# A change to a kernel

A Trainium2 kernel in raw Bass. Each change is traced through the code before it is run; then its result is given, and at the end why.

## The inputs

From the reference program:

~~~python
kernel_name = 'mk_xattn_ffn_d2_seqx_r4_33d37f'
~~~

The reference program's inputs, by name, type and shape:

~~~text
x: float32 [8, 256, 256]
ctx_1024: float32 [8, 256, 256]
L0_xattn_ln1_w: float32 [256]
L0_xattn_ln1_b: float32 [256]
L0_xattn_ln2_w: float32 [256]
L0_xattn_ln2_b: float32 [256]
L0_xattn_Wq: float32 [256, 1024]
L0_xattn_Wkv: float32 [256, 2048]
L0_xattn_Wo: float32 [1024, 256]
L0_ffn_w_router: float32 [16, 256]
L0_ffn_gate_up_proj: float32 [16, 256, 1024]
L0_ffn_down_proj: float32 [16, 512, 256]
L0_ffn_w_gate: float32 [512, 256]
L0_ffn_w_up: float32 [512, 256]
L0_ffn_w_down: float32 [256, 512]
L1_xattn_Wq: float32 [256, 256]
L1_xattn_bq: float32 [256]
L1_xattn_Wk: float32 [256, 256]
L1_xattn_bk: float32 [256]
L1_xattn_Wv: float32 [256, 256]
L1_xattn_bv: float32 [256]
L1_xattn_Wo: float32 [256, 256]
L1_xattn_bo: float32 [256]
L1_ffn_gate_w: float32 [8, 256]
L1_ffn_w_gate: float32 [8, 1024, 256]
L1_ffn_w_up: float32 [8, 1024, 256]
L1_ffn_w_down: float32 [8, 256, 1024]
~~~

## The kernel

This version passes the check below. Parts that the changes do not touch are left out, as marked.

~~~python
import math
from contextlib import ExitStack
import concourse.bass as bass
from concourse import mybir
F32 = mybir.dt.float32
F32R = mybir.dt.float32r
BF16 = mybir.dt.bfloat16
I32 = mybir.dt.int32
U32 = mybir.dt.uint32
ALU = mybir.AluOpType
ACT = mybir.ActivationFunctionType
AX = mybir.AxisListType
P = 128
EPS = 1e-5
# ... lines 15 to 18 left out
        self.eng, self.sem, self.n = eng, sem, 0
# ... lines 20 to 26 left out
def wait(eng, sem, value):
    if not isinstance(value, int) or value > 0:
        eng.wait_ge(sem, value)
# ... lines 30 to 42 left out
def attend_latents(nc, g, io):
    NB, S, D, KC = g.NB, g.S, g.D, g.KC
    N = 2 * S
    NC = N // P
    DH = 64
    PAIRS, GROUPS = 8, 4
    INNER = PAIRS * P
    QSCALE = 1.0 / DH ** 0.5
    with ExitStack() as ctx:
        def sb(name, shape, dt=F32):
            return ctx.enter_context(nc.sbuf_tensor(name, shape, dt))
        def psum(name, shape):
            return ctx.enter_context(nc.psum_tensor(name, shape, F32))
        def sem(name):
            return ctx.enter_context(nc.semaphore(name))
        ctx_in, lat, xn = sb("a_ctx_in", [P, 2, D]), sb("a_lat", [P, 2, D]), sb("a_xn", [P, 4, D])
        stats, mv, rstd = sb("a_stats", [P, 6, 6]), sb("a_mv", [P, 6, 2]), sb("a_rstd", [P, 6])
        var, tmp, guess = sb("a_var", [P, 4]), sb("a_tmp", [P, 4]), sb("a_guess", [P, 4], I32)
        affine, zeros = sb("a_affine", [P, 4, KC]), sb("a_zeros", [P, D])
        full = sb("a_full", [P, KC, N])
# ... lines 63 to 69 stand in the diff
        q_hh = [sb(f"a_q_hh{i}", [P, 2, S], F32R) for i in range(2)]
        q_l = [sb(f"a_q_l{i}", [P, 2, S], F32R) for i in range(2)]
        halves = [slice(0, DH), slice(DH, P)]
# ... lines 73 to 78 stand in the diff
        o_h, o_l = sb("a_o_h", [P, PAIRS, S], F32R), sb("a_o_l", [P, PAIRS, S], F32R)
        scores = [psum(f"a_s{i}", [P, N]) for i in range(2)]
        turned_p = [psum(f"a_t{i}", [P, NC, P]) for i in range(2)]
        out_p, k_p, v_p = psum("a_out_p", [P, 2, S]), psum("a_k_p", [P, N]), psum("a_v_p", [P, 2, 2 * P])
        q_p = psum("a_q_p", [P, N])
        loaded, const_in, zeroed, stored = sem("a_loaded"), sem("a_const_in"), sem("a_zeroed"), sem("a_stored")
        w_in = [sem(f"a_w_in{i}") for i in range(2)]
        wh_set, w_ready, ident_set, chain = sem("a_wh_set"), sem("a_w_ready"), sem("a_ident_set"), sem("a_chain")
        normed, inputs_turned, filled = sem("a_normed"), sem("a_inputs_turned"), sem("a_filled")
# ... lines 88 to 94 left out
        y_done, added = sem("a_y_done"), sem("a_added")
# ... lines 96 to 105 left out
        with nc.Block() as block:
            @block.sync
            def _(sp):
# ... lines 109 to 128 left out
                for i, name in enumerate(("L0_xattn_ln1_w", "L0_xattn_ln1_b", "L0_xattn_ln2_w", "L0_xattn_ln2_b")):
                    sp.dma_start(affine[:, i, :], io[name]).then_inc(const_in, 16)
# ... lines 131 to 133 left out
                for i in range(2, PIECES + OUT_PIECES):
                    load_piece(i)
# ... lines 136 to 144 stand in the diff
                    pool.wait_ge(kvh_set, KC * b + kc + 1)
                    pool.tensor_tensor(kvT_l[bp][:, kc, :], full[:, kc, :], kvT_h[bp][:, kc, :],
                                       ALU.subtract).then_inc(kvl_set, 1)
                def low_o(b, r):
                    pool.wait_ge(oh_set, PAIRS * b + r + 1)
                    pool.tensor_tensor(o_l[:, r, :], o_full[r % 4][:, :], o_h[:, r, :], ALU.subtract).then_inc(ol_set, 1)
# ... lines 151 to 163 left out
                def step(b, bp, first, last):
                    for r in range(PAIRS):
                        if r in (5, 6) and last < 2:
                            low_kv(b + 1, 1 - bp, r - 5)
                        if r >= 2:
                            low_o(b, r - 2)
                        elif not first:
                            low_o(b - 1, PAIRS + r - 2)
# ... lines 172 to 226 left out
                def turn(b, r, j):
                    s = PAIRS * b + r
                    pe.wait_ge(exp_set, 4 * s + j + 1)
                    wait(pe, odd_set if j % 2 else even_set, 2 * s + j // 2)
                    for c in range(NC):
                        ins = pe.transpose(turned_p[j % 2][:, c, :], probs[j][:, c * P:(c + 1) * P], g.ident[:, :])
                    ins.then_inc(t_done, 1)
# ... lines 234 to 396 left out
                high_o(NB - 1, PAIRS - 2)
                high_o(NB - 1, PAIRS - 1)
# ... lines 399 to 405 stand in the diff
                    link(dve.tensor_scalar(guess[:, 0:n], guess[:, 0:n], -1, 0x5f3759df, ALU.mult, ALU.add))
                def newton(n, src, dst, half):
# ... lines 408 to 413 left out
                def prepare(b, part):
# ... lines 415 to 452 left out
                    elif part == 18:
# ... lines 454 to 456 left out
                        ins.then_inc(normed, 1)
                def fill(b, kc):
                    dve.wait_ge(inputs_turned, KC * b + kc + 1)
                    wait(dve, kvl_set, KC * (b - 1) + kc + 1)
                    for which in range(2):
                        at = slice(which * S, (which + 1) * S)
# ... lines 463 to 468 stand in the diff
                        ins = dve.scalar_tensor_tensor(q_l[r % 2][half, h, :], q_p[half, 0:S], QSCALE,
                                                       q_hh[r % 2][half, h, :], ALU.mult, ALU.subtract)
# ... lines 471 to 491 left out
                def set_out(b, r):
# ... lines 493 to 495 left out
                    dve.tensor_copy(inverse_T[:, :], out_p[:, 1, :]).then_inc(invT_set, 1)
                    dve.wait_ge(invT_set, s + 1)
# ... lines 498 to 509 stand in the diff
                        if prev:
                            invert(*prev)
# ... lines 512 to 540 left out
                batches(dve, NB, step)
                invert(NB - 1, PAIRS - 1)
# ... lines 543 to 548 stand in the diff
            return [ctx.enter_context(nc.sbuf_tensor(f"{name}_{what}{i}", shape, dt)) for i in range(2)]
        def sem(what):
            return ctx.enter_context(nc.semaphore(f"{name}_{what}"))
        self.g = g
        NT = g.NT
        def of_tiles(what, shape):
            return ctx.enter_context(nc.sbuf_tensor(f"{name}_{what}", shape, F32))
        self.stats, self.mv = of_tiles("stats", [P, NT, 6]), of_tiles("mv", [P, NT, 2])
        self.std, self.rstd, self.tmp = of_tiles("std", [P, NT]), of_tiles("rstd", [P, NT]), of_tiles("tmp", [P, NT])
        self.xn = sb("xn", [P, 2, g.D], F32)
        self.full = sb("full", [P, g.KC, g.S], F32)
        self.have_var, self.have_std, self.normed = sem("have_var"), sem("have_std"), sem("normed")
        self.turned, self.filled = sem("turned"), sem("filled")
        self.high, self.low, self.chain = sem("high"), sem("low"), sem("chain")
# ... lines 563 to 572 left out
    def root(self, act):
        act.wait_ge(self.have_var, 1)
        act.activation(self.std[:, :], self.mv[:, :, 1], ACT.Sqrt, bias=self.g.eps[:, 0:1]).then_inc(self.have_std, 1)
    def apply(self, dve, b, par):
        wait(dve, self.turned, b - 1)
        for t in range(2):
            ins = dve.tensor_scalar(self.xn[par][:, t, :], self.g.x[:, bass.ds(2 * b + t, 1), :],
                                    self.mv[:, bass.ds(2 * b + t, 1), 0:1], self.rstd[:, bass.ds(2 * b + t, 1)],
                                    ALU.subtract, ALU.mult)
        ins.then_inc(self.normed, 1)
    def turn(self, pe, b, par):
        pe.wait_ge(self.normed, b + 1)
        wait(pe, self.filled, b - 1)
        for kc in range(self.g.KC):
            for t in range(2):
                ins = pe.transpose(self.ps[par][:, kc, t * P:(t + 1) * P],
                                   self.xn[par][:, t, kc * P:(kc + 1) * P], self.g.ident[:, :])
        ins.then_inc(self.turned, 1)
    def fill(self, dve, b, par):
        dve.wait_ge(self.turned, b + 1)
        dve.tensor_copy(self.full[par][:, :, :], self.ps[par][:, :, :]).then_inc(self.filled, 1)
    def take_high(self, act, b, par):
        act.wait_ge(self.filled, b + 1)
        act.activation(self.g.xT_h[:, :, bass.ds(b * self.g.S, self.g.S)], self.full[par][:, :, :],
                       ACT.Copy).then_inc(self.high, 1)
    def take_low(self, pool, b, par):
        at = bass.ds(b * self.g.S, self.g.S)
        pool.wait_ge(self.high, b + 1)
        pool.tensor_tensor(self.g.xT_l[:, :, at], self.full[par][:, :, :], self.g.xT_h[:, :, at],
                           ALU.subtract).then_inc(self.low, 1)
def batches(eng, NB, step):
    def body(i, first, last):
# ... lines 605 to 693 stand in the diff
            return ctx.enter_context(nc.sbuf_tensor(name, shape, dt))
        def psum(name, shape):
            return ctx.enter_context(nc.psum_tensor(name, shape, F32))
        def sem(name):
            return ctx.enter_context(nc.semaphore(name))
        top, score = sb("r_top", [P, NT]), sb("r_score", [P, NT])
        order, first = sb("r_order", [P, E]), sb("r_first", [P, NT])
        hot, hot_b = sb("r_hot", [P, NT, E]), sb("r_hot_b", [P, NT, E], BF16)
        before_w, ones_w = sb("r_before_w", [P, P], BF16), sb("r_ones_w", [P, P], BF16)
        within, sums = sb("r_within", [P, NT, E]), [sb(f"r_sums{i}", [P, NT, E]) for i in range(2)]
# ... lines 704 to 712 left out
        rows, rowsT = [sb(f"e_rows{i}", [P, D]) for i in range(AHEAD)], [sb(f"e_rowsT{i}", [P, KC, P]) for i in range(2)]
        w_in, w_out = [sb(f"e_w_in{i}", [P, KC, 2 * F]) for i in range(AHEAD)], [sb(f"e_w_out{i}", [P, FC, D]) for i in range(AHEAD)]
        e_silu, e_hidden = [sb(f"e_silu{i}", [P, FC, P]) for i in range(2)], [sb(f"e_hidden{i}", [P, FC, P]) for i in range(2)]
        result = [sb(f"e_result{i}", [P, D]) for i in range(2)]
        stats, mv = sb("g_stats", [P, TILES, 6]), sb("g_mv", [P, TILES, 2])
# ... lines 718 to 731 stand in the diff
        high, low, summed, added = sem("s_high"), sem("s_low"), sem("s_summed"), sem("s_added")
# ... lines 733 to 737 left out
        stored = [sem(f"e_stored{i}") for i in range(2)]
        routed = [sem(f"g_routed{i}") for i in range(GROUPS)]
        rstd_set, normed = sem("g_rstd_set"), sem("g_normed")
        turned, xh_set, xl_set = sem("g_turned"), sem("g_xh_set"), sem("g_xl_set")
        raw_in, raw_set, wh_set, wl_set = sem("g_raw_in"), sem("g_raw_set"), sem("g_wh_set"), sem("g_wl_set")
# ... lines 743 to 746 left out
        with nc.Block() as block:
            @block.sync
            def _(sp):
                def load_weights(j):
# ... lines 751 to 753 left out
                    sp.dma_start(w_in[q][:, :, :], in_dram[:, bass.ds(expert, 1), :, :]).then_inc(w_in_in[q], 16)
                    wait(sp, e_summed, j - AHEAD + 1)
                    sp.dma_start(w_out[q][:, :, :], out_dram[:, bass.ds(expert, 1), :, :]).then_inc(w_out_in[q], 16)
# ... lines 757 to 764 stand in the diff
                sp.dma_start(g.bias_o[:, :], io["L1_xattn_bo"].partition_broadcast(P)).then_inc(raw_in, 16)
                sp.wait_ge(blocks_set, 1)
                load_weights(0)
                sp.wait_ge(hidden_set, FC * EARLY - 4)
                load_weights(1)
                sp.wait_ge(scattered, 16 * NT)
                for j in range(AHEAD):
                    load_rows(j)
                sp.wait_ge(hidden_set, FC * EARLY)
                load_weights(2)
                for j in range(AHEAD, BLOCKS):
                    load_rows(j)
# ... lines 777 to 782 stand in the diff
                          allow_small_or_imprecise_dtypes=True).then_inc(const_set, 1)
# ... lines 784 to 788 left out
                for t in range(NT):
                    pool.wait_ge(scaled, t + 1)
                    pool.indirect_dma_start(g.rows_in[:, :], bass.IndirectOffsetOnAxis(ap=g.row_of[:, t:t + 1], axis=0),
# ... lines 792 to 798 stand in the diff
                for par in range(2):
                    pool.wait_ge(stored[par], 16 * len(range(par, BLOCKS, 2)))
                for t in range(NT):
                    if t < TILES * EARLY:
                        pool.wait_ge(added, t // TILES + 1)
# ... lines 804 to 809 left out
            def _(pe):
# ... lines 811 to 819 left out
                def down(grp):
                    pe.wait_ge(low, FC * (grp + 1))
                    wait(pe, added, grp)
                    passes = [(h, w, c) for c in range(FC)
                              for h, w in ((hid_h, sw_h), (hid_h, sw_l), (hid_l, sw_h))]
                    for t in range(TILES):
                        for k, (h, w, c) in enumerate(passes):
# ... lines 827 to 837 stand in the diff
                    pe.wait_ge(hot_set, 1)
# ... lines 839 to 861 left out
                def turn_sums(b):
                    pe.wait_ge(normed, b + 1)
                    wait(pe, xl_set, b - 1)
                    for kc in range(KC):
                        for t in range(2):
# ... lines 867 to 875 stand in the diff
                turn_rows(0)
# ... lines 877 to 886 left out
                contract(BLOCKS - 1)
# ... lines 888 to 894 stand in the diff
            @block.scalar
            def _(act):
# ... lines 897 to 904 left out
                def weigh_rows(tiles):
                    for t in tiles:
                        act.activation(g.xn[:, t, :], g.xn[:, t, :], ACT.Copy, scale=score[:, t:t + 1]).then_inc(scaled, 1)
# ... lines 908 to 911 left out
                def apply(b):
                    grp = b // 2
                    act.wait_ge(rstd_set, grp + 1)
                    wait(act, turned, b - 1)
                    for t in range(2):
                        i = b % 2 * 2 + t
                        ins = act.activation(xn[b % 2][:, t, :], g.x[:, 2 * b + t, :], ACT.Identity,
                                             bias=shift[grp % 2][:, i:i + 1], scale=rstd[grp % 2][:, i:i + 1])
                    ins.then_inc(normed, 1)
# ... lines 921 to 941 stand in the diff
                    act.activation(e_silu[j % 2][:, :, :], gate_ps[j % 2][:, :].rearrange("p (c t) -> p c t", t=P),
# ... lines 943 to 956 left out
            def _(dve):
# ... lines 958 to 960 left out
                def along(ap, n):
                    return ap.unsqueeze(2).to_broadcast([P, ap.shape[-1], n])
                def running(bufs, at, n):
                    src, k = 0, 1
                    while k < n:
# ... lines 966 to 968 left out
                        src, k = 1 - src, 2 * k
                    return bufs[src]
# ... lines 971 to 979 stand in the diff
                        link(dve.tensor_tensor(hot[:, :, :], hot[:, :, :], along(first[:, :], E), ALU.is_equal))
                        dve.tensor_copy(hot_b[:, :, :], hot[:, :, :]).then_inc(hot_set, 1)
# ... lines 982 to 1004 left out
                    elif part == 4:
                        link(dve.tensor_tensor(past[:, :, :], along(block_start[:, :], E), over(end[:, :], BLOCKS), ALU.is_ge))
                        link(dve.tensor_reduce(block_f[:, :], past[:, :, :], AX.X, ALU.add))
                        link(dve.tensor_scalar(block_f[:, :], block_f[:, :], float(E - 1), None, ALU.min))
# ... lines 1009 to 1017 stand in the diff
                    dve.tensor_tensor(hidden[n % 2][:, :], up_ps[n % 2][:, :], silu[n % 2][:, :], ALU.mult).then_inc(hidden_set, 1)
# ... lines 1019 to 1024 stand in the diff
                        dve.wait_ge(routed[grp], 16 * TILES)
                    for i in range(2):
                        at = slice(grp * TILES + 2 * i, grp * TILES + 2 * i + 2)
                        ins = dve.tensor_tensor(g.x[:, at, :], g.x[:, at, :], sum_ps[i][:, :, :], ALU.add)
                    ins.then_inc(added, 1)
# ... lines 1030 to 1033 left out
                def normalise(grp):
# ... lines 1035 to 1049 left out
                    for _ in range(3):
# ... lines 1051 to 1054 left out
                        src = dst
                    dve.scalar_tensor_tensor(shift[grp % 2][:, :], mv[:, :, 0], -1.0, dst, ALU.mult, ALU.mult).then_inc(rstd_set, 1)
                def low_x(b):
# ... lines 1058 to 1069 stand in the diff
                add(EARLY - 1)
                set_rowsT(0)
# ... lines 1072 to 1084 left out
                normalise(1)
                for b in range(NB):
                    low_x(b)
                    grp = b // 2 + 2
                    if b % 2 and grp < GROUPS:
                        if grp == GROUPS - 1:
                            add(grp)
                        normalise(grp)
def attend_context(nc, g, io):
    NB, S, D, KC = g.NB, g.S, g.D, g.KC
    HEADS, DH, PAD = 16, 16, 32
    FOUR, STEPS, PER = 4, 8, P // DH
    with ExitStack() as ctx:
        def sb(name, shape, dt=F32):
            return ctx.enter_context(nc.sbuf_tensor(name, shape, dt))
        def psum(name, shape):
            return ctx.enter_context(nc.psum_tensor(name, shape, F32))
        def sem(name):
            return ctx.enter_context(nc.semaphore(name))
# ... lines 1104 to 1123 left out
        ctx_in, zeroed, chain, mask_set = sem("h_ctx_in"), sem("h_zeroed"), sem("h_chain"), sem("h_mask_set")
# ... lines 1125 to 1131 left out
        y_done, added, biased = sem("h_y_done"), sem("h_added"), sem("h_biased")
# ... lines 1133 to 1135 left out
            def _(sp):
                for b in range(NB):
                    wait(sp, ctxl_set, b)
                    sp.dma_start(ctx_raw[:, :, :], ctx_dram[:, :, b * S:(b + 1) * S]).then_inc(ctx_in, 16)
# ... lines 1140 to 1420 left out
def norm_and_gate(nc, g, io):
    NB, S, KC, E = g.NB, g.S, g.KC, g.E2
    with ExitStack() as ctx:
        def sem(name):
            return ctx.enter_context(nc.semaphore(name))
        gate = ctx.enter_context(nc.sbuf_tensor("k_gate", [P, KC, E], F32))
        logit_ps = [ctx.enter_context(nc.psum_tensor(f"k_logit{i}", [P, 2, E], F32)) for i in range(2)]
        gate_in, logit_done, logit_set, kept = sem("k_gate_in"), sem("k_logit_done"), sem("k_logit_set"), sem("k_kept")
        stored = sem("k_stored")
        norm = Norm(ctx, nc, g, "k")
# ... lines 1431 to 1433 left out
            def _(sp):
                sp.dma_start(gate[:, :, :], io["L1_ffn_gate_w_T"].rearrange("(c p) e -> p c e", p=P)).then_inc(gate_in, 16)
                sp.dma_start(io["out"].rearrange("b (t p) d -> p (b t) d", p=P), g.x[:, :, :]).then_inc(stored, 16)
                for b in range(NB):
                    sp.wait_ge(kept, b + 1)
                    sp.dma_start(xn_rows[:, b, :, :], g.xn[:, 2 * b:2 * b + 2, :]).then_inc(stored, 16)
                sp.wait_ge(stored, 16 * NB + 16)
            @block.scalar
            def _(act):
                def take_logits(b, par):
                    act.wait_ge(logit_done, b + 1)
                    act.activation(g.logits2[:, :, bass.ds(b, 1), :].rearrange("p t b e -> p t (b e)"),
                                   logit_ps[par][:, :, :], ACT.Copy).then_inc(logit_set, 1)
                def step(b, par, first, last):
                    act.wait_ge(norm.normed, b + 1)
                    act.activation(g.xn[:, bass.ds(2 * b, 2), :], norm.xn[par][:, :, :], ACT.Copy).then_inc(kept, 1)
                    if not first:
                        take_logits(b - 1, 1 - par)
                norm.root(act)
                batches(act, NB, step)
                take_logits(NB - 1, 1)
# ... lines 1455 to 1464 left out
                def step(b, par, first, last):
                    norm.turn(pe, b, par)
                    if not first:
                        route(b - 1, 1 - par)
# ... lines 1469 to 1474 left out
                def fill(b, par):
                    wait(dve, logit_done, b - 1)
                    norm.fill(dve, b, par)
                def step(b, par, first, last):
                    wait(dve, kept, b - 1)
                    norm.apply(dve, b, par)
                    if not first:
                        fill(b - 1, 1 - par)
# ... lines 1483 to 1502 left out
def choose_and_run(nc, g, io):
    NB, S, D, KC, E, SLOTS = g.NB, g.S, g.D, g.KC, g.E2, g.SLOTS
    ROWS = NB * E
    CHUNKS = g.I // P
    N = NB * SLOTS
    TILES = N // P
    W = 2 * KC * P + D
    RAWS = 4
    with ExitStack() as ctx:
        def sb(name, shape, dt=F32):
            return ctx.enter_context(nc.sbuf_tensor(name, shape, dt))
        def psum(name, shape):
            return ctx.enter_context(nc.psum_tensor(name, shape, F32))
        def sem(name):
            return ctx.enter_context(nc.semaphore(name))
# ... lines 1518 to 1527 left out
        rows = sb("n_rows", [P, TILES, D])
        xin_h, xin_l = [sb(f"n_xin_h{i}", [P, KC, N], F32R) for i in range(2)], [sb(f"n_xin_l{i}", [P, KC, N], F32R) for i in range(2)]
        raw = [sb(f"n_raw{i}", [P, W]) for i in range(RAWS)]
# ... lines 1531 to 1536 left out
        sum_ps = [psum(f"n_sum{i}", [P, 2, D]) for i in range(TILES // 2)]
# ... lines 1538 to 1541 left out
        listed, chain = sem("t_listed"), sem("t_chain")
        raw_in = [sem(f"n_raw_in{i}") for i in range(RAWS)]
        wh_set, wl_set, gated, upped = sem("n_wh_set"), sem("n_wl_set"), sem("n_gated"), sem("n_upped")
        silu_set, hidden_set, high, low = sem("n_silu_set"), sem("n_hidden_set"), sem("n_high"), sem("n_low")
# ... lines 1546 to 1550 left out
        def along(ap):
            return ap.unsqueeze(2).to_broadcast([P, 2 * NB, E])
        with nc.Block() as block:
            @block.sync
            def _(sp):
                for c in range(E * CHUNKS):
                    wait(sp, wl_set, c - RAWS + 1)
                    sp.dma_start(raw[c % RAWS][:, :], io["L1_ffn_w"][c // CHUNKS, c % CHUNKS, :, :]
                                 ).then_inc(raw_in[c % RAWS], 16)
# ... lines 1560 to 1596 left out
                def high_w(c):
                    act.wait_ge(raw_in[c % RAWS], 16 * (c // RAWS + 1))
                    wait(act, downed, c - RAWS + 1)
                    act.activation(w_h[c % RAWS][:, :], raw[c % RAWS][:, :], ACT.Copy).then_inc(wh_set, 1)
# ... lines 1601 to 1742 left out
        def _(sp):
            for first, last in runs:
                sp.sem_clear(range(first, last + 1))
def program(nc, io):
    g = Shared()
    g.NB, g.S, g.D = io["x"].shape
    g.KC, g.NT = g.D // P, g.NB * g.S // P
    g.E, _, two_f = io["L0_ffn_gate_up_proj"].shape
    g.F = two_f // 2
    g.BLOCKS = g.NT + g.E - 1
    g.E2, chunks = io["L1_ffn_w"].shape[:2]
    g.I, g.SLOTS = chunks * P, g.S // g.E2 * 2
# ... lines 1755 to 1757 left out
    with ExitStack() as whole:
        def keep(ctx, name, shape, dt=F32):
            return ctx.enter_context(nc.sbuf_tensor(name, shape, dt))
        g.x = keep(whole, "x", [P, g.NT, g.D])
# ... lines 1762 to 1770 stand in the diff
            g.w_l = [keep(ctx, f"w2_l{i}", [P, g.KC, g.D], F32R) for i in range(3)]
            g.out_h = keep(ctx, "out2_h", [P, g.KC, g.D], F32R)
            g.out_l = keep(ctx, "out2_l", [P, g.KC, g.D], F32R)
            g.bias_q, g.bias_k = keep(ctx, "bias_q", [P, g.KC]), keep(ctx, "bias_k", [P, g.KC])
# ... lines 1775 to 1786 stand in the diff
            clear_semaphores(nc)
        g.logits2 = keep(whole, "logits2", [P, 2, g.NB, g.E2])
        g.affinity = keep(whole, "affinity", [P, 2, g.NB * g.E2])
        with ExitStack() as ctx:
            g.xn = keep(ctx, "xn3", [P, g.NT, g.D])
            norm_and_gate(nc, g, io)
            clear_semaphores(nc)
# ... lines 1794 to 1813 left out
    down = a["L1_ffn_w_down"].reshape(e, d, i // P, P).transpose(0, 2, 3, 1)
# ... lines 1815 to 1822 left out
    arrays, io = {}, {}
    for name, a in lay_out(inputs).items():
        arrays[f"in_{name}"] = a
        io[name] = nc.dram_tensor(f"in_{name}", a.shape, mybir.dt.from_np(a.dtype), kind="ExternalInput").ap()
# ... lines 1827 to 1829 left out
~~~

## The check

Each version is built for the chip and then run in the instruction-level simulator with its race detector on. The run must end, and the outputs must be finite and agree with the reference within bounds. A version can fail by a data race, a semaphore race, a deadlock, NaN or inf, wrong values, a read of memory that it has not written, or a refusal by the build. The simulator fills memory that was never written with NaN and refuses most reads of bytes that still belong to an earlier tile.

## Change 1, to the kernel above

~~~diff
--- before.py
+++ after.py
@@ -63,7 +63,7 @@
         kvT_h = [sb(f"a_kvT_h{i}", [P, KC, N], F32R) for i in range(2)]
         kvT_l = [sb(f"a_kvT_l{i}", [P, KC, N], F32R) for i in range(2)]
         PIECES, OUT_PIECES = GROUPS, 2
-        raw = [sb(f"a_raw{i}", [P, 3 * KC * N // 2]) for i in range(2)]
+        raw = g.spare
         w_h, w_l = sb("a_w_h", [P, 3, KC, INNER], F32R), sb("a_w_l", [P, 3, KC, INNER], F32R)
         out_h, out_l = sb("a_out_h", [P, PAIRS, D], F32R), sb("a_out_l", [P, PAIRS, D], F32R)
         k_hl = [[sb(f"a_k_hl{i}{h}", [P, N], F32R) for h in range(2)] for i in range(2)]
@@ -73,6 +73,8 @@
         v = [sb(f"a_v{i}", [P, NC, 2 * P]) for i in range(2)]
         probs = [sb(f"a_p{i}", [P, N]) for i in range(4)]
         probsT = [[sb(f"a_pT{i}{h}", [P, NC, S]) for h in range(2)] for i in range(2)]
+        done, next_stats, next_mv = sb("a_done", [P, 2, D]), sb("a_next_stats", [P, 2, 6]), sb("a_next_mv", [P, 2, 2])
+        next_var, next_tmp, next_guess = sb("a_next_var", [P, 2]), sb("a_next_tmp", [P, 2]), sb("a_next_guess", [P, 2], I32)
         negmax, total, inverse = sb("a_negmax", [P, 4]), sb("a_total", [P, 2, 2, 2]), sb("a_inverse", [P, 2, 2, 2])
         inverses = [sb(f"a_inverses{i}", [P, 2, 2, DH]) for i in range(2)]
         inverse_T, o_full = sb("a_inverse_T", [P, S]), [sb(f"a_o{i}", [P, S]) for i in range(4)]
@@ -136,9 +138,15 @@
                 sp.wait_ge(zeroed, 3)
                 sp.dma_start(g.rows_in.rearrange("(j p) d -> p j d", p=P),
                              zeros[:, :].unsqueeze(1).to_broadcast([P, g.BLOCKS, D])).then_inc(stored, 16)
+                sp.wait_ge(w_ready, PIECES + OUT_PIECES)
+                for i, (w, name) in enumerate(zip(g.shared_raw, ("gate", "up"))):
+                    sp.dma_start(w, io[f"L0_ffn_w_{name}_T"].rearrange("(c p) n -> p c n", p=P)).then_inc(stored, 16)
+                down_dram = io["L0_ffn_w_down_T"].rearrange("(i c p) n -> p i c n", i=2, p=P)
+                for i, w in enumerate(g.shared_raw[2:]):
+                    sp.dma_start(w, down_dram[:, i]).then_inc(stored, 16)
                 with sp.Fori(2, NB) as b:
                     load(b)
-                sp.wait_ge(stored, 16)
+                sp.wait_ge(stored, 16 * 5)
             @block.gpsimd
             def _(pool):
                 def low_kv(b, bp, kc):
@@ -399,7 +407,7 @@
             @block.vector
             def _(dve):
                 link = Chain(dve, chain)
-                PARTS = 19
+                PARTS, MEASURES = 19, 9
                 def seed_root(n):
                     link(dve.tensor_scalar(var[:, 0:n], mv[:, 0:4, 1] if n == 4 else mv[:, 4:6, 1], EPS, None, ALU.add))
                     link(dve.tensor_scalar(guess[:, 0:n], var[:, 0:n].bitcast(I32), 1, None, ALU.logical_shift_right))
@@ -463,6 +471,30 @@
                         ins = dve.tensor_scalar(full[:, kc, at], q_p[:, at], affine[:, 2 * which, kc:kc + 1],
                                                 affine[:, 2 * which + 1, kc:kc + 1], ALU.mult, ALU.add)
                     ins.then_inc(filled, 1)
+                def measure(b, part):
+                    at = bass.ds(2 * b, 2)
+                    rstd_of = g.rstd[:, at]
+                    if part == 0:
+                        for t in range(2):
+                            ins = dve.bn_stats(next_stats[:, t, :], done[:, t, :])
+                        link(ins)
+                    elif part == 1:
+                        for t in range(2):
+                            ins = dve.bn_aggr(next_mv[:, t, :], next_stats[:, t, :])
+                        link(ins)
+                        dve.tensor_copy(g.mean[:, at], next_mv[:, :, 0])
+                        link(dve.tensor_scalar(next_var[:, :], next_mv[:, :, 1], EPS, None, ALU.add))
+                    elif part == 2:
+                        link(dve.tensor_scalar(next_guess[:, :], next_var[:, :].bitcast(I32), 1, None, ALU.logical_shift_right))
+                        link(dve.tensor_scalar(next_guess[:, :], next_guess[:, :], -1, 0x5f3759df, ALU.mult, ALU.add))
+                    else:
+                        src = next_guess[:, :].bitcast(F32) if part < 5 else rstd_of
+                        if part % 2:
+                            link(dve.tensor_tensor(next_tmp[:, :], src, src, ALU.mult))
+                            link(dve.tensor_tensor(next_tmp[:, :], next_tmp[:, :], next_var[:, :], ALU.mult))
+                        else:
+                            link(dve.tensor_scalar(next_tmp[:, :], next_tmp[:, :], -0.5, 1.5, ALU.mult, ALU.add))
+                            link(dve.tensor_tensor(rstd_of, src, next_tmp[:, :], ALU.mult))
                 def low_q(b, r):
                     dve.wait_ge(qh_set, PAIRS * b + r + 1)
                     for h, half in enumerate(halves):
@@ -498,12 +530,16 @@
                     dve.tensor_tensor(o_full[r % 4][:, :], out_p[:, 0, :], inverse_T[:, :], ALU.mult).then_inc(o_set, 1)
                 def add(b):
                     dve.wait_ge(y_done, b + 1)
-                    rows = g.x[:, bass.ds(2 * b, 2), :]
-                    dve.tensor_tensor(rows, rows, q_p[:, :].rearrange("p (t d) -> p t d", t=2), ALU.add).then_inc(added, 1)
+                    rows, sums = g.x[:, bass.ds(2 * b, 2), :], q_p[:, :].rearrange("p (t d) -> p t d", t=2)
+                    link(dve.tensor_tensor(done[:, :, :], rows, sums, ALU.add))
+                    dve.tensor_tensor(rows, rows, sums, ALU.add).then_inc(added, 1)
                 def step(b, bp, first, last):
                     def between(r, j):
-                        if last < 2 and 4 * r + j < PARTS:
-                            prepare(b + 1, 4 * r + j)
+                        if 4 * r + j < PARTS:
+                            if last < 2:
+                                prepare(b + 1, 4 * r + j)
+                        elif not first and 4 * r + j < PARTS + MEASURES:
+                            measure(b - 1, 4 * r + j - PARTS)
                     for r in range(PAIRS):
                         prev, nxt = before(b, r, first), after(b, r, bp, last)
                         maximum(b, r, 0)
@@ -543,6 +579,8 @@
                 set_odd(NB - 1, PAIRS - 1, 3)
                 set_out(NB - 1, PAIRS - 1)
                 add(NB - 1)
+                for part in range(MEASURES):
+                    measure(NB - 1, part)
 class Norm:
     def __init__(self, ctx, nc, g, name):
         def sb(what, shape, dt):
@@ -605,89 +643,13 @@
         step(2 * i, 0, first, 1 if last else 0)
         step(2 * i + 1, 1, False, 2 if last else 0)
     unrolled(eng, NB // 2, body)
-def norm_and_route(nc, g, io):
-    NB, KC, E = g.NB, g.KC, g.E
-    with ExitStack() as ctx:
-        def sem(name):
-            return ctx.enter_context(nc.semaphore(name))
-        router = ctx.enter_context(nc.sbuf_tensor("c_router", [P, KC, E], F32))
-        logit_ps = [ctx.enter_context(nc.psum_tensor(f"c_logit{i}", [P, 2, E], F32)) for i in range(2)]
-        r_in, logit_done, logit_set, kept = sem("c_r_in"), sem("c_logit_done"), sem("c_logit_set"), sem("c_kept")
-        raw = [ctx.enter_context(nc.sbuf_tensor(f"c_raw{i}", w.shape, F32)) for i, w in enumerate(g.shared_h)]
-        raw_in, wh_set, wl_set = [sem(f"c_raw_in{i}") for i in range(3)], sem("c_wh_set"), sem("c_wl_set")
-        norm = Norm(ctx, nc, g, "c")
-        with nc.Block() as block:
-            @block.sync
-            def _(sp):
-                for i, name in enumerate(("gate", "up", "down")):
-                    sp.dma_start(raw[i][:, :, :], io[f"L0_ffn_w_{name}_T"].rearrange("(c p) n -> p c n", p=P)).then_inc(raw_in[i], 16)
-                sp.dma_start(router[:, :, :], io["L0_ffn_w_router_T"].rearrange("(c p) e -> p c e", p=P)).then_inc(r_in, 16)
-            @block.gpsimd
-            def _(pool):
-                for i in range(3):
-                    pool.wait_ge(wh_set, i + 1)
-                    pool.tensor_tensor(g.shared_l[i][:, :, :], raw[i][:, :, :], g.shared_h[i][:, :, :], ALU.subtract).then_inc(wl_set, 1)
-                batches(pool, NB, lambda b, par, first, last: norm.take_low(pool, b, par))
-            @block.scalar
-            def _(act):
-                def keep(b, par):
-                    act.wait_ge(norm.normed, b + 1)
-                    act.activation(g.xn[:, bass.ds(2 * b, 2), :], norm.xn[par][:, :, :], ACT.Copy).then_inc(kept, 1)
-                def take_logits(b, par):
-                    act.wait_ge(logit_done, b + 1)
-                    act.activation(g.logits[:, bass.ds(2 * b, 2), :], logit_ps[par][:, :, :],
-                                   ACT.Copy).then_inc(logit_set, 1)
-                def step(b, par, first, last):
-                    keep(b, par)
-                    if not first:
-                        norm.take_high(act, b - 1, 1 - par)
-                        take_logits(b - 1, 1 - par)
-                for i in range(3):
-                    act.wait_ge(raw_in[i], 16)
-                    act.activation(g.shared_h[i][:, :, :], raw[i][:, :, :], ACT.Copy).then_inc(wh_set, 1)
-                norm.root(act)
-                batches(act, NB, step)
-                norm.take_high(act, NB - 1, 1)
-                take_logits(NB - 1, 1)
-            @block.tensor
-            def _(pe):
-                def route(b, par):
-                    pe.wait_ge(norm.filled, b + 1)
-                    wait(pe, logit_set, b - 1)
-                    for t in range(2):
-                        for kc in range(KC):
-                            ins = pe.matmul(logit_ps[par][:, t, :], norm.full[par][:, kc, t * P:(t + 1) * P],
-                                            router[:, kc, :], start=(kc == 0), stop=(kc == KC - 1))
-                    ins.then_inc(logit_done, 1)
-                def step(b, par, first, last):
-                    norm.turn(pe, b, par)
-                    if not first:
-                        route(b - 1, 1 - par)
-                pe.wait_ge(r_in, 16)
-                batches(pe, NB, step)
-                route(NB - 1, 1)
-            @block.vector
-            def _(dve):
-                link = Chain(dve, norm.chain)
-                def fill(b, par):
-                    wait(dve, norm.low, b - 1)
-                    wait(dve, logit_done, b - 1)
-                    norm.fill(dve, b, par)
-                def step(b, par, first, last):
-                    wait(dve, kept, b - 1)
-                    norm.apply(dve, b, par)
-                    if not first:
-                        fill(b - 1, 1 - par)
-                norm.moments(dve, link)
-                batches(dve, NB, step)
-                fill(NB - 1, 1)
 def run_mixture(nc, g, io):
     NB, S, NT, E, D, KC, F, BLOCKS = g.NB, g.S, g.NT, g.E, g.D, g.KC, g.F, g.BLOCKS
     FC = F // P
     N = 512
     TILES = N // P
     GROUPS = NT // TILES
-    EARLY = 3
+    EARLY = 4
     AHEAD = 3
     with ExitStack() as ctx:
         def sb(name, shape, dt=F32):
@@ -718,14 +680,20 @@
         var, tmp, guess = sb("g_var", [P, TILES]), sb("g_tmp", [P, TILES]), sb("g_guess", [P, TILES], I32)
         rstd, shift = [sb(f"g_rstd{i}", [P, TILES]) for i in range(2)], [sb(f"g_shift{i}", [P, TILES]) for i in range(2)]
         xn = [sb(f"g_xn{i}", [P, 2, D]) for i in range(2)]
-        raw = [sb(f"g_raw{i}", [P, KC, D]) for i in range(4)]
+        raw = [w[:, i * KC * D:(i + 1) * KC * D].rearrange("p (c n) -> p c n", c=KC) for w in g.spare for i in range(2)]
+        router, router_h, router_l = (sb(f"r_router{i}", [P, KC, E], dt) for i, dt in enumerate((F32, F32R, F32R)))
+        SPLITS = [(g.shared_h[i][:, :, :], g.shared_l[i][:, :, :], g.shared_raw[i]) for i in range(2)]
+        SPLITS += [(g.shared_h[2][:, 2 * i:2 * i + 2, :], g.shared_l[2][:, 2 * i:2 * i + 2, :], g.shared_raw[2 + i]) for i in range(2)]
         splits = [(g.w_h[i], g.w_l[i]) for i in range(3)] + [(g.out_h, g.out_l)]
         gate_ps, up_ps = [psum(f"m_gate{i}", [P, N]) for i in range(2)], [psum(f"m_up{i}", [P, N]) for i in range(2)]
         sum_ps = [psum(f"m_sum{i}", [P, 2, D]) for i in range(2)]
         small = [psum(f"m_small{i}", [P, KC, S]) for i in range(2)]
         count_ps, total_ps = (small[0][:, i, :].rearrange("p (t e) -> p t e", e=E) for i in range(2))
+        logits = sum_ps[1][:, 0, :].rearrange("p (t e) -> p t e", e=E)
         rowsT_ps, result_ps = small[0][:, :, 0:P], small[1][:, 0, :]
         const_set, ones_set, hot_set, counted = sem("r_const_set"), sem("r_ones_set"), sem("r_hot_set"), sem("r_counted")
+        r_in, sh_set, sl_set, rh_set, rl_set = sem("r_in"), sem("s_sh_set"), sem("s_sl_set"), sem("r_rh_set"), sem("r_rl_set")
+        x_normed, x_turned, x_high, x_low, logits_done = sem("x_normed"), sem("x_turned"), sem("x_high"), sem("x_low"), sem("r_logits_done")
         top_set, score_set, scaled = sem("r_top_set"), sem("r_score_set"), sem("r_scaled")
         row_set, blocks_set, scattered, chain = sem("r_row_set"), sem("r_blocks_set"), sem("r_scattered"), sem("r_chain")
         gated, upped, silu_set, hidden_set = sem("s_gated"), sem("s_upped"), sem("s_silu_set"), sem("s_hidden_set")
@@ -757,8 +725,10 @@
                 def load_rows(j):
                     wait(sp, rows_turned, j - AHEAD + 1)
                     sp.dma_start(rows[j % AHEAD][:, :], rows_dram[:, j, :]).then_inc(rows_in[j % AHEAD], 16)
+                sp.dma_start(router[:, :, :], io["L0_ffn_w_router_T"].rearrange("(c p) e -> p c e", p=P)).then_inc(r_in, 16)
+                sp.wait_ge(sl_set, 4)
                 for dst, name in zip(raw, ("Wq", "Wk", "Wv", "Wo")):
-                    sp.dma_start(dst[:, :, :], io[f"L1_xattn_{name}_T"].rearrange("(c p) n -> p c n", p=P)).then_inc(raw_in, 16)
+                    sp.dma_start(dst, io[f"L1_xattn_{name}_T"].rearrange("(c p) n -> p c n", p=P)).then_inc(raw_in, 16)
                 sp.dma_start(g.bias_q[:, :], io["L1_xattn_bq"]).then_inc(raw_in, 16)
                 sp.dma_start(g.bias_k[:, :], io["L1_xattn_bk"]).then_inc(raw_in, 16)
                 sp.dma_start(g.bias_v[:, :], io["L1_xattn_bv"].partition_broadcast(P)).then_inc(raw_in, 16)
@@ -777,6 +747,13 @@
                     load_weights(j)
             @block.gpsimd
             def _(pool):
+                for i in range(len(SPLITS)):
+                    high_w, low_w, raw_w = SPLITS[i]
+                    pool.wait_ge(sh_set, i + 1)
+                    pool.tensor_tensor(low_w, raw_w, high_w, ALU.subtract).then_inc(sl_set, 1)
+                    if i == 1:
+                        pool.wait_ge(rh_set, 1)
+                        pool.tensor_tensor(router_l[:, :, :], router[:, :, :], router_h[:, :, :], ALU.subtract).then_inc(rl_set, 1)
                 pool.iota(order[:, :], [[-1, E]], base=E, channel_multiplier=0,
                           allow_small_or_imprecise_dtypes=True).then_inc(const_set, 1)
                 pool.iota(block_start[:, :], [[P, BLOCKS]], base=0, channel_multiplier=0,
@@ -792,7 +769,7 @@
                                             g.xn[:, t, :], None).then_inc(scattered, 16)
                 for n, (high_w, low_w) in enumerate(splits):
                     pool.wait_ge(wh_set, n + 1)
-                    pool.tensor_tensor(low_w[:, :, :], raw[n][:, :, :], high_w[:, :, :], ALU.subtract).then_inc(wl_set, 1)
+                    pool.tensor_tensor(low_w[:, :, :], raw[n], high_w[:, :, :], ALU.subtract).then_inc(wl_set, 1)
                 for j in range(BLOCKS):
                     pool.wait_ge(result_set, j + 1)
                     pool.dma_start(results_dram[:, j, :], result[j % 2][:, :]).then_inc(stored[j % 2], 16)
@@ -827,11 +804,48 @@
                             ins = pe.matmul(sum_ps[t // 2][:, t % 2, :], h[:, c, t * P:(t + 1) * P], w[2][:, c, :],
                                             start=(k == 0), stop=(k == len(passes) - 1))
                     ins.then_inc(summed, 1)
+                def turn_x(b):
+                    pe.wait_ge(x_normed, b + 1)
+                    wait(pe, x_low, b - 1)
+                    for kc in range(KC):
+                        for t in range(2):
+                            ins = pe.transpose(small[b % 2][:, kc, t * P:(t + 1) * P],
+                                               g.xn[:, 2 * b + t, kc * P:(kc + 1) * P], g.ident[:, :])
+                    ins.then_inc(x_turned, 1)
+                def find_logits(b):
+                    pe.wait_ge(x_low, b + 1)
+                    for t in range(2 * b, 2 * b + 2):
+                        at = slice(t * P, (t + 1) * P)
+                        passes = [(x, w, kc) for kc in range(KC)
+                                  for x, w in ((g.xT_h, router_h), (g.xT_h, router_l), (g.xT_l, router_h))]
+                        for k, (x, w, kc) in enumerate(passes):
+                            ins = pe.matmul(logits[:, t, :], x[:, kc, at], w[:, kc, :], start=(k == 0), stop=(k == len(passes) - 1))
+                    if b == NB - 1:
+                        ins.then_inc(logits_done, 1)
                 def shared(n, first):
                     wait(pe, hidden_set, n - 1)
+                    if n % FC == 0 and n // FC * 2 < NB:
+                        pe.wait_ge(x_low, 2 * (n // FC) + 2)
+                    if n == 0:
+                        pe.wait_ge(sl_set, 1)
                     product(gate_ps[n % 2], 0, n, gated)
+                    if n < NB // 2:
+                        if n == 0:
+                            pe.wait_ge(rl_set, 1)
+                        find_logits(2 * n)
+                        if 2 * n + 2 < NB:
+                            turn_x(2 * n + 2)
+                    if n == 0:
+                        pe.wait_ge(sl_set, 2)
                     product(up_ps[n % 2], 1, n, upped)
+                    if n < NB // 2:
+                        find_logits(2 * n + 1)
+                        if 2 * n + 3 < NB:
+                            turn_x(2 * n + 3)
                     if n % FC == 0 and n > first:
+                        if n == FC:
+                            pe.wait_ge(sl_set, 4)
+                            pe.wait_ge(hot_set, 1)
                         down(n // FC - 1)
                 def count():
                     pe.wait_ge(const_set, 3)
@@ -867,9 +881,11 @@
                             ins = pe.transpose(small[b % 2][:, kc, t * P:(t + 1) * P],
                                                xn[b % 2][:, t, kc * P:(kc + 1) * P], g.ident[:, :])
                     ins.then_inc(turned, 1)
+                turn_x(0)
+                turn_x(1)
                 for n in range(FC * EARLY):
                     shared(n, 0)
-                    if n == 0:
+                    if n == FC:
                         count()
                 down(EARLY - 1)
                 pe.wait_ge(row_set, 1)
@@ -888,7 +904,8 @@
                 pe.wait_ge(e_hidden_set, BLOCKS)
                 for n in range(FC * EARLY, FC * GROUPS):
                     shared(n, FC * EARLY)
-                down(GROUPS - 1)
+                if EARLY < GROUPS:
+                    down(GROUPS - 1)
                 pe.wait_ge(result_set, BLOCKS)
                 for b in range(NB):
                     turn_sums(b)
@@ -921,21 +938,38 @@
                 def high_x(b):
                     act.wait_ge(turned, b + 1)
                     act.activation(g.xT_h[:, :, b * S:(b + 1) * S], small[b % 2][:, :, :], ACT.Copy).then_inc(xh_set, 1)
+                def high_w(i):
+                    act.activation(SPLITS[i][0], SPLITS[i][2], ACT.Copy).then_inc(sh_set, 1)
+                def take_high(b):
+                    act.wait_ge(x_turned, b + 1)
+                    act.activation(g.xT_h[:, :, b * S:(b + 1) * S], small[b % 2][:, :, :], ACT.Copy).then_inc(x_high, 1)
+                high_w(0)
+                act.wait_ge(r_in, 16)
+                act.activation(router_h[:, :, :], router[:, :, :], ACT.Copy).then_inc(rh_set, 1)
+                take_high(0)
+                high_w(1)
+                take_high(1)
+                high_w(2)
+                high_w(3)
                 for n in range(FC * EARLY):
                     silu_of(n)
-                    if n == 0:
+                    if 2 * n + 2 < NB:
+                        take_high(2 * n + 2)
+                    if n == 4:
                         act.wait_ge(top_set, 1)
                         act.activation(score[:, :], top[:, :], ACT.Sigmoid).then_inc(score_set, 1)
                     high_of(n)
-                    if n == 0:
+                    if 2 * n + 3 < NB:
+                        take_high(2 * n + 3)
+                    if n == 4:
                         act.wait_ge(score_set, 1)
-                    if n < 4:
-                        weigh_rows(range(n * NT // 4, (n + 1) * NT // 4))
-                    else:
-                        if n == 4:
+                    if n in range(4, 8):
+                        weigh_rows(range((n - 4) * NT // 4, (n - 3) * NT // 4))
+                    elif n >= 8:
+                        if n == 8:
                             act.wait_ge(raw_set, 1)
-                        if n - 4 < len(splits):
-                            act.activation(splits[n - 4][0][:, :, :], raw[n - 4][:, :, :], ACT.Copy).then_inc(wh_set, 1)
+                        if n - 8 < len(splits):
+                            act.activation(splits[n - 8][0][:, :, :], raw[n - 8], ACT.Copy).then_inc(wh_set, 1)
                 for j in range(BLOCKS):
                     act.wait_ge(e_gated, j + 1)
                     wait(act, e_hidden_set, j - 1)
@@ -971,9 +1005,10 @@
                 upto, end = sums[(NT - 1).bit_length() % 2], ends[(E - 1).bit_length() % 2]
                 def route(part):
                     if part == 0:
-                        dve.tensor_reduce(top[:, :], g.logits[:, :, :], AX.X, ALU.max).then_inc(top_set, 1)
+                        dve.wait_ge(logits_done, 1)
+                        dve.tensor_reduce(top[:, :], logits, AX.X, ALU.max).then_inc(top_set, 1)
                         dve.wait_ge(top_set, 1)
-                        link(dve.tensor_tensor(hot[:, :, :], g.logits[:, :, :], along(top[:, :], E), ALU.is_equal))
+                        link(dve.tensor_tensor(hot[:, :, :], logits, along(top[:, :], E), ALU.is_equal))
                         dve.wait_ge(const_set, 3)
                         link(dve.tensor_tensor(hot[:, :, :], hot[:, :, :], over(order[:, :], NT), ALU.mult))
                         link(dve.tensor_reduce(first[:, :], hot[:, :, :], AX.X, ALU.max))
@@ -1009,9 +1044,22 @@
                         dve.tensor_copy(g.block_expert[:, :], block_f[:, :]).then_inc(blocks_set, 1)
                 def scale_queries():
                     dve.wait_ge(raw_in, 16 * 8)
-                    dve.tensor_scalar(raw[0][:, :, :], raw[0][:, :, :], 1.0 / D ** 0.5, None, ALU.mult)
+                    dve.tensor_scalar(raw[0], raw[0], 1.0 / D ** 0.5, None, ALU.mult)
                     dve.tensor_scalar(g.bias_q[:, :], g.bias_q[:, :], 1.0 / D ** 0.5, None, ALU.mult).then_inc(raw_set, 1)
+                def apply(b):
+                    for t in range(2 * b, 2 * b + 2):
+                        ins = dve.tensor_scalar(g.xn[:, t, :], g.x[:, t, :], g.mean[:, t:t + 1], g.rstd[:, t:t + 1],
+                                                ALU.subtract, ALU.mult)
+                    ins.then_inc(x_normed, 1)
+                def take_low(b):
+                    dve.wait_ge(x_high, b + 1)
+                    at = slice(b * S, (b + 1) * S)
+                    dve.tensor_tensor(g.xT_l[:, :, at], small[b % 2][:, :, :], g.xT_h[:, :, at], ALU.subtract).then_inc(x_low, 1)
                 def shared(n):
+                    if 2 * n + 2 < NB:
+                        take_low(2 * n + 2)
+                        if 2 * n + 4 < NB:
+                            apply(2 * n + 4)
                     dve.wait_ge(silu_set, n + 1)
                     dve.wait_ge(upped, n + 1)
                     wait(dve, low, n - 1)
@@ -1019,6 +1067,10 @@
                     dve.wait_ge(high, n + 1)
                     dve.tensor_tensor(hid_l[:, n % FC, :], hidden[n % 2][:, :], hid_h[:, n % FC, :],
                                       ALU.subtract).then_inc(low, 1)
+                    if 2 * n + 3 < NB:
+                        take_low(2 * n + 3)
+                        if 2 * n + 5 < NB:
+                            apply(2 * n + 5)
                 def add(grp):
                     dve.wait_ge(summed, grp + 1)
                     if grp >= EARLY:
@@ -1058,12 +1110,17 @@
                     dve.wait_ge(xh_set, b + 1)
                     at = slice(b * S, (b + 1) * S)
                     dve.tensor_tensor(g.xT_l[:, :, at], small[b % 2][:, :, :], g.xT_h[:, :, at], ALU.subtract).then_inc(xl_set, 1)
-                route(0)
+                for b in range(2):
+                    apply(b)
+                for b in range(2):
+                    take_low(b)
+                for b in range(2, 4):
+                    apply(b)
                 for n in range(FC * EARLY):
                     shared(n)
-                    if n < 4:
-                        route(n + 1)
-                    elif n == 4:
+                    if n in range(3, 8):
+                        route(n - 3)
+                    elif n == 8:
                         scale_queries()
                     if n % FC == 1 and n > FC:
                         add(n // FC - 1)
@@ -1762,9 +1819,15 @@
         g.ident, g.eps = keep(whole, "ident", [P, P]), keep(whole, "eps", [P, 1])
         g.row_of = keep(whole, "row_of", [P, g.NT], U32)
         g.block_expert = keep(whole, "block_expert", [P, g.BLOCKS], I32)
-        attend_latents(nc, g, io)
-        clear_semaphores(nc)
-        with ExitStack() as ctx:
+        g.mean, g.rstd = keep(whole, "mean", [P, g.NT]), keep(whole, "rstd", [P, g.NT])
+        ctx = ExitStack()
+        with ctx:
+            g.spare = [keep(ctx, f"spare{i}", [P, 3 * g.KC * g.S]) for i in range(2)]
+            half = g.KC * g.F
+            g.shared_raw = [w[:, 0:half].rearrange("p (c n) -> p c n", c=g.KC) for w in g.spare]
+            g.shared_raw += [w[:, half:].rearrange("p (c n) -> p c n", c=2) for w in g.spare]
+            attend_latents(nc, g, io)
+            clear_semaphores(nc)
             g.xT_h = keep(ctx, "xT_h", [P, g.KC, g.NB * g.S], F32R)
             g.xT_l = keep(ctx, "xT_l", [P, g.KC, g.NB * g.S], F32R)
             g.w_h = [keep(ctx, f"w2_h{i}", [P, g.KC, g.D], F32R) for i in range(3)]
@@ -1775,12 +1838,9 @@
             g.bias_v, g.bias_o = keep(ctx, "bias_v", [P, g.D]), keep(ctx, "bias_o", [P, g.D])
             with ExitStack() as inner:
                 g.xn = keep(inner, "xn", [P, g.NT, g.D])
-                g.logits = keep(inner, "logits", [P, g.NT, g.E])
                 shapes = ([P, g.KC, g.F], [P, g.KC, g.F], [P, g.F // P, g.D])
                 g.shared_h = [keep(inner, f"shared_h{i}", shape, F32R) for i, shape in enumerate(shapes)]
                 g.shared_l = [keep(inner, f"shared_l{i}", shape, F32R) for i, shape in enumerate(shapes)]
-                norm_and_route(nc, g, io)
-                clear_semaphores(nc)
                 run_mixture(nc, g, io)
                 clear_semaphores(nc)
             attend_context(nc, g, io)
~~~

### Trace

1. Hunks in order.
 - `raw = g.spare`: the latent weight staging becomes two kept buffers.
 - New `done` and `next_*` tiles in `attend_latents`.
 - Sync: a wait on `w_ready`, four loads into `g.shared_raw`, final `stored` wait 16*5.
 - `MEASURES = 9`; `measure` writes `g.mean`, `g.rstd`; `add` also writes `done`; `between` and the tail call `measure`.
 - `norm_and_route` removed; `EARLY` 3 to 4.
 - `run_mixture`: `raw` as views of `g.spare`, router tiles, `SPLITS`, `logits` in `sum_ps[1]`, semaphores `r_in`, `sh_set`, `sl_set`, `rh_set`, `rl_set`, `x_*`, `logits_done`.
 - Sync waits `sl_set` 4; Pool splits weights; PE gets `turn_x`, `find_logits`, extra waits; `count` moves to n == FC; last `down` guarded.
 - ACT: `high_w`, `take_high`, weighing at n 4 to 7, splits at n 8 to 11.
 - DVE: `apply`, `take_low`, `route` at n 3 to 7, `scale_queries` at 8.
 - `program`: allocates mean, rstd, spare; drops `g.logits`.

2. Sizes. `q_p` [P, 2S] is viewed as `(t d)` with t=2, so S = D, and one 2 KiB bank gives N = 512, so S = D = 256 and KC = 2. `SPLITS` cuts `shared_h[2]` into 2 x 2 chunks, so FC = 4 and F = 512. Each spare has 3*2*256 = 1536 columns; `half` = 1024, leaving 512 = 2 x 256. Four views of 512 fit for `raw`. GROUPS = NT//4 = NB//2. In the old code the printed late adds are only `if grp == GROUPS - 1: add(grp)`, after early adds 0, 1 and 2. That fits GROUPS = 4, NB = 8, NT = 16, as does the new guard `if EARLY < GROUPS`.

3. Can the shared weights land in `g.spare` while the latent weights are being split? `sp.wait_ge(w_ready, PIECES + OUT_PIECES)` asks for 6, one per piece. The incrementing lines are left out; by name the count follows the last split. The final wait of 80 matches five DMAs of 16.

4. `measure`. Parts 19 to 27 of `4 * r + j` run it as 0 to 8, all inside r ≤ 6. `between` tests PARTS first, so the last batch still measures. Each dependent pair is linked. The copy to `g.mean` follows the linked `bn_aggr`. Newton parts 3/4, 5/6 and 7/8 read guess, then `rstd_of`. `added` is incremented only by the second, in-place addition, after the linked write of `done`. Where `step` calls `add` is left out.

5. Start of the mixture, for a deadlock. DVE applies 0 and 1; PE turns 0 and 1. ACT runs `high_w(0)`, router high, `take_high(0)`, `high_w(1)`, `take_high(1)`. DVE takes lows 0 and 1, then applies 2 and 3. Pool needs `sh_set` 1, 2, then `rh_set`, then 3, 4: all issued by ACT before its loop. PE at n = 0 needs `x_low` 2, `sl_set` 1, `rl_set` 1, then `turn_x(2)` with `x_normed` 3 and `x_low` 1. ACT does silu 0, then `take_high(2)`; DVE does `take_low(2)`, then hidden 0; ACT high 0, `take_high(3)`; DVE low 0, `take_low(3)`. The chain advances. At n = 3 `find_logits(7)` waits `x_low` 8, and `take_low(7)` comes at n = 2. Groups at n = 4, 8, 12 need `x_low` 4, 6, 8.

6. PSUM reuse. `turn_x(b)` waits `x_low` b-1, and `take_low` follows `x_high`, so both readers of `small[b % 2]` precede it. `count` writes `small[0]` after n = 4; PE already waited `x_low` 7, past batch 6. `logits` lies in `sum_ps[1]`; each tile's group finishes before the next starts, on separate columns. `down(0)` waits `hot_set` 1, which follows both reads of `logits` in `route(0)`.

7. Does ACT's weighing overwrite `g.xn` before PE turned it? Weighing starts at n = 4, and `take_high(7)` at n = 2 waited `x_turned` 8, after all PE reads. That closes it. `scale_queries` at n = 8 waits 128 on `raw_in`, matching eight loads; those follow `sl_set` 4, the last Pool read of the staged weights.

8. `EARLY = 4`, the callers of `add`. In the DVE loop n runs 0 to 15, and `if n % FC == 1 and n > FC` gives `add(0)` at 5, `add(1)` at 9, `add(2)` at 13. Then `add(EARLY - 1)` is `add(3)`. PE supplies `summed` 1, 2, 3 at n = 4, 8, 12, and `down(EARLY - 1)` gives 4. PE's late `down(GROUPS - 1)` is now guarded off. Is the DVE's late add guarded too? The last loop has no hunk: at b = 3, grp = 3 // 2 + 2 = 3, `if grp == GROUPS - 1: add(grp)`. So `add(3)` runs a second time.

9. The second `add(3)` by hand. `dve.wait_ge(summed, 4)` has long been met, so there is no hang. `if grp >= EARLY:` is 3 >= 4, false, so `dve.wait_ge(routed[grp], 16 * TILES)` is skipped. It then reads and writes `g.x[:, 12:16, :]`, adding `sum_ps` once more. Under the old value 3 the test held, and this wait ordered it after the routed results.

10. What else touches tiles 12 to 15 then? On Pool `if t < TILES * EARLY: pool.wait_ge(added, t // TILES + 1)` now covers t = 12 to 15 and waits `added` 4, the first `add(3)`. The following lines are left out; the pairing of `added` before and `routed` after shows that they bring the routed result into the rows of `g.x`. Those DMAs complete on `routed[3]`. Before the second addition the DVE has waited for `xh_set` up to 4 through `low_x(3)`, which concerns batches 0 to 3, or groups 0 and 1; `normalise(2)` at b = 1 concerns group 2. None of the printed waits carries `routed[3]`. The Trainium skill's DMA page says that data has landed only when the full semaphore count has arrived, and that nothing orders DMAs across the engines, so completion of an earlier group proves nothing about group 3.

11. Could the double addition be harmless? `sum_ps` still holds group 3's shared result, since rows and results use `small`. The shared output of four tiles would be counted twice, so values are wrong even on a kind schedule. `added` reaching 5 meets no printed wait badly.

12. Space: spares replace two staging sets and add 12 KiB to `attend_context`; the total cannot be formed. The other new operands are SBUF tiles for Pool and SBUF or single PSUM inputs for DVE, which are legal.

13. Weighing. The front half holds together. The repeated `add(3)` is certain. It is met first as an unordered access: the DVE's read and write of `g.x` tiles 12 to 15 against the routed DMAs to the same rows. With the race detector on, that should be reported before the wrong sums reach the output comparison. Wrong values are the second possibility.

Verdict before the run: it fails with a data race (chance of passing: 5 in 100).

### Result

The version failed with a data race.

~~~text
RaceCondition: Single-core race (core 0)
READ(x) without proper synchronization with prior op WRITE(x) that updates g_routed3 to 16, but this READ only waited on g_routed3 >= 0. The prior op is SDMA packets on SWDGE queue 0 (qPoolDynamic) engines 0,1,2,3,4,5,6,7,8,9,10,11,12,13,14,15 (#59 on engine 0).
Prior Instruction I-10587 :  PL DMACopy out=[dt.float32@x_set+3072:[[4096, 128], [1, 256]]] in=[dt.float32@rows_out_set:[[256, 3968], [1, 256]], dt.uint32@row_of_set+12:[[16, 128], [1, 1]], R[Pool_last_index_10585]] queue=qPoolDynamic mode=Copy oob_is_err=True cce_op=AluOpType.add single_packet=False ant_dge_precooked=False  update:S[g_routed3]+=16
Current Instruction I-13078 : DVE TensorTensor wait:S[s_summed]>=4 out=[dt.float32@x_set+3072:[[4096, 128], [1, 512]]] in=[dt.float32@x_set+3072:[[4096, 128], [1, 512]], dt.float32@m_sum0_set:[[512, 128], [1, 512]]] op=AluOpType.add 
~~~

## Trying a fix

Steps 8 to 10 found it: the current instruction is the repeated `add(3)`, waiting `s_summed` 4 but `g_routed3` 0, after the Pool DMA into `x` at 3072, tile 12. The late call must follow `EARLY`; waiting alone would leave the sum doubled.

~~~diff
--- before.py
+++ after.py
@@ -1145,5 +1145,5 @@
                     grp = b // 2 + 2
                     if b % 2 and grp < GROUPS:
-                        if grp == GROUPS - 1:
+                        if grp >= EARLY:
                             add(grp)
                         normalise(grp)
~~~

No late `add` runs at `EARLY = 4`, so group 3 is added once, before its routed DMAs, and `added` ends at 4. The risk is `normalise(3)`, which now reads tiles 12 to 15 first and needs `routed[3]`. Its opening lines are left out, but group 2, also added early before the change, reaches `normalise(2)` with no printed wait, so a wait there is likely. Later phases remain unproved. Chance of passing: 83 in 100.

The patched version passed the check.

The run bears out that the repeated `add(3)` was the fault, and the patch cures it without adding order or giving up an overlap or any part of the change; it was not run on a chip. The forecast guessed at the left-out opening of `normalise` for the wait on `routed[3]`. The run reports no race there, but does not show which line supplies the order. No other printed place needs mending.

## Why change 1 failed

An addition into rows that Pool also updates by DMA must either come before the `added` count that releases Pool, or wait on `routed` for that group. `add` chooses between the two by `EARLY`, so its caller has to make the same choice. Before the change, `EARLY = 3` made the late call the only `add(3)`, and it kept its wait.

A chip would be harmed. By the code, the shared result is added twice even when the second call and the DMAs do not overlap in time. Where they overlap, the Trainium skill's DMA page says that an accumulate reads its destination and writes it later with nothing holding the bytes in between, so a write can also be lost. Neither was run on a chip.

The trace in hindsight. The verdict before the run was right. Steps 8 and 9 decided it. One count is off: step 12 says that the spares replace two staging sets, but they stand in for three, `a_raw`, `c_raw` and `g_raw`; nothing rests on it.

Step 10 inferred from left-out lines that the routed DMAs write the rows of `g.x`; the message settles this, showing an accumulating DMA into `x`. Steps 3 and 4 also touched left-out lines: the increments of `w_ready` and the place where `add` is called. The patched version, which differs from the failing one in a single condition, raised no complaint there.

The doubled sum named in step 11 has the same cause, and the patched version passed the comparison of outputs.

To carry over. When a constant that splits work into an early and a late part is changed, check every place that tests for the late part, including those written with another expression such as `GROUPS - 1`, so that each piece is done once and in the order that its part needs.
